# A change to a kernel

A Trainium2 kernel in raw Bass. Each change is traced through the code before it is run; then its result is given, and at the end why.

## The inputs

From the reference program:

~~~python
kernel_name = 'mk_prb_d1_jaxref_r8_0222c1'
~~~

The reference program's inputs, by name, type and shape:

~~~text
L0_attn_q_input: float32 [4, 512, 256]
L0_attn_Wq: float32 [256, 256]
L0_attn_bq: float32 [256]
L0_attn_Wk: float32 [16, 256]
L0_attn_bk: float32 [16]
L0_attn_Wv: float32 [16, 256]
L0_attn_bv: float32 [16]
L0_attn_Wo: float32 [256, 256]
L0_attn_bo: float32 [256]
L0_ffn_w_router: float32 [256, 32]
L0_ffn_corr_bias: float32 [32]
L0_ffn_gate_w: float32 [32, 256, 176]
L0_ffn_up_w: float32 [32, 256, 176]
L0_ffn_down_w: float32 [32, 176, 256]
L0_ffn_sh_gate_w: float32 [256, 352]
L0_ffn_sh_up_w: float32 [256, 352]
L0_ffn_sh_down_w: float32 [352, 256]
~~~

## The kernel

This version passes the check below. Parts that the changes do not touch are left out, as marked.

~~~python
from contextlib import ExitStack
import numpy as np
import concourse.bass as bass
from concourse import mybir
F32 = mybir.dt.float32
BF16 = mybir.dt.bfloat16
F16 = mybir.dt.float16
U32 = mybir.dt.uint32
I32 = mybir.dt.int32
ALU = mybir.AluOpType
ACT = mybir.ActivationFunctionType
AX = mybir.AxisListType.X
P = 128
B, T, D = 4, 512, 256
NTOK = B * T
NT = NTOK // P
IT = T // P
KC = D // P
NH, HD = 16, 16
E, M = 32, 176
# ... lines 21 to 28 stand in the diff
ROW = D + E
HUGE = 3e38
BIG = 1e30
EPS = 1e-5
SCALE = 0.25
ST_GROUP = 4
class Stream:
    def __init__(self, sem):
        self.sem, self.count, self.ops, self.seen = sem, 0, [], {}
    def __call__(self, op, after=(), signal=True):
        waits = []
        for token in after:
            if token is None:
                continue
            sem, value = token
            if self.seen.get(id(sem), 0) < value:
                self.seen[id(sem)] = value
                waits.append((sem, value))
        if signal:
            self.count += 1
        self.ops.append((waits, op, (self.sem, 1) if signal else None))
        return (self.sem, self.count) if signal else None
    def dma(self, op, sem, after=()):
        self(op, after, signal=False)
        sem[1] += 16
        self.ops[-1] = (self.ops[-1][0], op, (sem[0], 16))
        return (sem[0], sem[1])
    def wait(self, after):
        self(None, after, signal=False)
    def play(self, eng):
        for waits, op, inc in self.ops:
            for sem, value in waits:
                eng.wait_ge(sem, value)
            if op is not None:
# ... lines 63 to 70 stand in the diff
            return ctx.enter_context(nc.sbuf_tensor(name, shape, dt))
        def dsem(name):
            return [ctx.enter_context(nc.semaphore(name)), 0]
        weights = sb("weights", [P, E * WCOL])
        top = [EARLY * WCOL]
        def carve(shape, dt=F32, parts=P):
            n = int(np.prod(shape))
            words = (n * mybir.dt.size(dt) + 31) // 32 * 8
            v = weights[0:parts, top[0]:top[0] + words]
            top[0] += words
            if dt != F32:
                v = v.bitcast(dt)
            v = v[:, 0:n]
            names = "abcd"[:len(shape)]
            if len(shape) > 1:
                v = v.rearrange(f"p ({' '.join(names)}) -> p {' '.join(names)}",
                                **dict(zip(names, shape)))
# ... lines 88 to 115 stand in the diff
        var = carve([NT])
        scores = carve([NT, E])
        sfc = carve([NT, E + 2])
        pairs = carve([2, NT, G])
        gsum = carve([NT, G + 4])
        top8 = carve([NT, 8])
        gsel = carve([NT, G + 4])
        masked = carve([NT, E + 2])
        picked = carve([NT, E + 2])
        sel = carve([NT, E])
        selb = carve([NT, E], BF16)
        comb = carve([NT, E])
# ... lines 128 to 130 left out
        ends = carve([E])
        offs = carve([E])
        pos = carve([NT, E])
        pos8 = carve([NT, 8])
# ... lines 135 to 153 stand in the diff
        mrow = carve([3, P])
        mpart = carve([2, 3, P], BF16)
        lrec = carve([2, IT, ST_GROUP])
        xin = carve([NT, D])
        xin_flat = xin.rearrange("p t d -> p (t d)")
        pexp = [xin_flat[:, i * 2 * T:(i + 1) * 2 * T].rearrange("p (a b) -> p a b", a=2) for i in range(4)]
        NXN = 8
# ... lines 161 to 172 stand in the diff
            v = xflat[:, slot_at[0]:slot_at[0] + n]
            slot_at[0] += n
            return v
        NXG = 8
        xg = [slot_view(ROW) for _ in range(NXG)]
        xgT = [slot_view(D).rearrange("p (a b) -> p a b", a=KC) for _ in range(2)]
        sg = [slot_view(M) for _ in range(2)]
        hh = [slot_view(M) for _ in range(2)]
        hT = [slot_view(2 * P).rearrange("p (a b) -> p a b", a=2) for _ in range(2)]
        NY = 6
        ys = [attT[:, 0, D * i:D * i + D] for i in range(NY)]
        assert slot_at[0] <= KC * NTOK
        bank = ctx.enter_context(nc.psum_tensor("bank", [P, 8, 512], F32))
        rows_d = nc.dram_tensor("rows_d", [NTOK, ROW], F32).ap()
        q_d = nc.dram_tensor("q_d", [B, 3, D, T], BF16).ap()
        k_d = nc.dram_tensor("k_d", [B, 3, HD, T], BF16).ap()
# ... lines 189 to 204 stand in the diff
        huge = [pool(lambda e, v=v: e.memset(v, HUGE)) for v in (sfc, masked, gsum)][-1]
        zero = dve(lambda e: e.memset(zero_sb, 0.0))
        free = [None] * 8
        xnT_ready, xn_read, row_out = [], [None] * NXN, [None] * 4
        row_s = [dsem(f"row_s{i}") for i in range(4)]
        rstd_ready = [None] * (NT // 2)
        def statistics(g):
            for t in (2 * g, 2 * g + 1):
                st = dve(lambda e, t=t: e.bn_stats(stats[:, t, :], xin[:, t, :]), [x_in[g]])
                ag = dve(lambda e, t=t: e.bn_aggr(mv[:, t, :], stats[:, t, :]), [st])
            ve = pool(lambda e: e.tensor_scalar(rstd[:, 2 * g:2 * g + 2], mv[:, 2 * g:2 * g + 2, 1], EPS, None,
                                                ALU.add), [ag])
            rstd_ready[g] = pool(lambda e: e.tensor_tensor(rstd[:, 2 * g:2 * g + 2], rstd[:, 2 * g:2 * g + 2],
                                                           var[:, 2 * g:2 * g + 2], ALU.pow), [ve, power])
        def normalize(g):
            for t in (2 * g, 2 * g + 1):
                s = t % NXN
                nm = dve(lambda e, t=t, s=s: e.tensor_scalar(xn[:, s, :], xin[:, t, :], mv[:, t, 0:1],
                                                             rstd[:, t:t + 1], ALU.subtract, ALU.mult),
                         [rstd_ready[g], xn_read[s], row_out[g % 4]])
# ... lines 225 to 232 stand in the diff
                    bank[:, b, 0:D].rearrange("p (a b) -> p a b", a=KC)), [tr])
                xnT_ready.append(free[b])
            s = 2 * g % NXN
            row_out[g % 4] = act.dma(lambda e: e.dma_start(
# ... lines 237 to 247 stand in the diff
        proj_unit = [0]
        def project(b, c, q):
            rows = P if c < KC else HD
            for k in range(KC):
# ... lines 252 to 270 stand in the diff
            wrote_qk[b].append(parts_free[i])
        def stack(b):
            for r in range(6):
                sp.dma(lambda e, r=r: e.dma_start(
                    qs[b % 2][16 * r:16 * r + 16, :, :],
                    q_d[b, QP[r]].rearrange("(d h) t -> d h t", h=NH)), stk_s[b % 4],
                    wrote_qk[b] + [st_read[b - 2] if b >= 2 else None])
                stacked[b] = sp.dma(lambda e, r=r: e.dma_start(
                    ks[b % 2][16 * r:16 * r + 16, :], k_d[b, KP[r]]), stk_s[b % 4])
        values_ready, scored = [None] * 2, [None] * 2
        def values_and_logits(h):
            b = 6 + h
            for t in range(8 * h, 8 * h + 8):
# ... lines 284 to 290 stand in the diff
                v_sb[:, 8 * h:8 * h + 8, 0:HD], vr[:, :, 0:HD],
                bv_sb.unsqueeze(1).to_broadcast([P, 8, HD]), ALU.add), [mm, vones])
            free[b] = scored[h] = act(lambda e, h=h, vr=vr: e.activation(
                scores[:, 8 * h:8 * h + 8, :], vr[:, :, HD:HD + E], ACT.Sigmoid), [mm, values_ready[h]])
        tok = {}
        grp = sfc[:, :, 0:E].rearrange("p t (g k) -> p t g k", k=GE)
        def route_groups():
            cb_b = cb_sb.unsqueeze(1).to_broadcast([P, NT, E])
            prev = dve(lambda e: e.tensor_tensor(sfc[:, :, 0:E], scores, cb_b, ALU.add), scored + [huge])
            for n, (a, c) in enumerate(((0, 1), (0, 2), (0, 3), (1, 2), (1, 3), (2, 3))):
                dst = gsum[:, :, 0:G] if n == 0 else pairs[:, 0]
# ... lines 302 to 321 left out
        comb_s = dsem("comb_s")
# ... lines 323 to 329 left out
        def route_ranks():
# ... lines 331 to 333 left out
            for t in range(NT - 1):
                n = NT - 1 - t
                rk = pe(lambda e, t=t, n=n: e.matmul(
                    bank[:, 4, (t + 1) * E:].rearrange("p (t e) -> p t e", e=E), mask_sb[:, 4, :],
                    selb[:, t, :].unsqueeze(1).to_broadcast([P, n, E]), start=False, stop=True,
                    skip_group_check=True), signal=(n == 1))
            tot = pe(lambda e: e.matmul(bank[:, 5, :], mask_sb[:, 4, :], selb2, start=True, stop=True), [free[5]])
            c1 = free[5] = dve(lambda e: e.tensor_reduce(
                cnt, bank[:, 5, :].rearrange("p (t e) -> p e t", e=E), AX, ALU.add), [tot])
            tok["rank"] = free[4] = dve(lambda e: e.tensor_copy(
# ... lines 344 to 350 stand in the diff
                     [tok["ntile"]])
            c5 = dve(lambda e: e.tensor_reduce(offs, cmp_a, AX, ALU.add), [c4])
            c6 = tok["ends"] = dve(lambda e: e.tensor_tensor(ends, offs, ntile, ALU.add), [c5])
            tok["offs"] = dve(lambda e: e.tensor_scalar(offs, offs, float(P), 1.0, ALU.mult, ALU.add), [c6])
        def route_places():
            p1 = dve(lambda e: e.tensor_tensor(pos, pos, offs.unsqueeze(1).to_broadcast([P, NT, E]), ALU.add),
                     [tok["rank"], tok["offs"]])
            p2 = dve(lambda e: e.tensor_tensor(pos, pos, sel, ALU.mult), [p1])
            for t in range(NT):
                p3 = dve(lambda e, t=t: e.max(pos8[:, t, :], pos[:, t, :]), [p2])
            k6 = slice(0, TOPK)
            p4 = dve(lambda e: e.tensor_scalar(posu[:, :, k6], pos8[:, :, k6], -1.0, None, ALU.add), [p3])
            p5 = dve(lambda e: e.tensor_scalar(hiu[:, :, k6], posu[:, :, k6], 7, None, ALU.logical_shift_right), [p4])
            p6 = dve(lambda e: e.tensor_scalar(lou[:, :, k6], posu[:, :, k6], P - 1, None, ALU.bitwise_and), [p4])
            dve(lambda e: e.tensor_copy(hi[:, :, k6], hiu[:, :, k6]), [p5])
            tok["places"] = dve(lambda e: e.tensor_copy(lo[:, :, k6], lou[:, :, k6]), [p6])
        def route_experts():
# ... lines 368 to 389 stand in the diff
                                                start=(q == 0), stop=(q == NOH - 1)),
                        [tok["slot_marks"], tok["row_marks"], free[7]], signal=(q == NOH - 1))
            oh_read[0] = mm
            if b == 0:
                free[7] = dve(lambda e: e.tensor_copy(table, bank[:, 7, 0:P]), [mm])
            else:
                free[7] = dve(lambda e: e.tensor_tensor(table, bank[:, 7, 0:P], table, ALU.add), [mm, tok["table"]])
            tok["table"] = free[7]
        S_BANKS, O_BANK, X_BANK = (4, 5), 6, 7
        unit = [0]
        red = [None] * B
        def max_units(b):
# ... lines 402 to 406 left out
            def run(i, h0, nh):
# ... lines 408 to 410 left out
                for h in range(h0, h0 + nh):
# ... lines 412 to 415 left out
                    mm = pe(lambda e, o=o: e.matmul(
                        bank[:, sbk, o + w - P:o + w], mask_sb[:, 0, :], mask_sb[:, 1, :],
                        start=False, stop=True, skip_group_check=True), [masks_ready], signal=(h == h0 + nh - 1))
                red[b] = free[sbk] = dve(lambda e: e.tensor_reduce(
                    mx[:, b % 2, h0:h0 + nh, i],
                    bank[:, sbk, 0:nh * w].rearrange("p (h s) -> p h s", h=nh), AX, ALU.max),
                    [mm, max_read[b % 2]])
            return [lambda a=a: run(*a) for a in units]
        max_s = [dsem(f"max_s{i}") for i in range(2)]
        max_read, mpart_free, max_in = [None, None], [None, None], [None] * B
        def max_rows(b):
            i = b % 2
# ... lines 428 to 434 stand in the diff
            r1 = dve(lambda e: e.tensor_tensor(mrow[0:n, 1, :], mrow[0:n, 0, :], mpart[0:n, i, 0, :], ALU.subtract), [h1])
            m1 = dve(lambda e: e.tensor_copy(mpart[0:n, i, 1, :], mrow[0:n, 1, :]), [r1])
            l1 = dve(lambda e: e.tensor_tensor(mpart[0:n, i, 2, :], mrow[0:n, 1, :], mpart[0:n, i, 1, :], ALU.subtract), [m1])
            for j in range(3):
                mpart_free[i] = max_in[b] = sp.dma(lambda e, j=j: e.dma_start(
                    qs[i][96 + j:97 + j, :, :].rearrange("p h (i t) -> p (h i) t", t=P),
                    mpart[0:n, i, j, :]), max_s[i], [l1])
# ... lines 442 to 446 left out
        attT_ready = [None] * B
        def attend(b, between):
            i2 = b % 2
            def scores_of(g, j, pair):
                c0, w = j * P, T - j * P
                s2 = su[0] % 2
# ... lines 453 to 455 left out
                for k in range(2):
# ... lines 457 to 461 left out
                    mm = pe(lambda e, sbk=sbk: e.matmul(
# ... lines 463 to 470 left out
            places = 3 * len(steps) - 9
            at = [0, 0]
# ... lines 473 to 494 left out
            heads_out(b, *turned)
            for half in range(2):
                xb = 6 + half
                for i in range(2 * half, 2 * half + 2):
# ... lines 499 to 505 stand in the diff
            att_free[0] = tr
            attT_ready[b] = free[7]
        att_done = [None]
        def value(b, g, j, made):
            c0, w = j * P, T - j * P
            for k in range(ST_GROUP):
                px, ex = made[k // 2]
                mm = pe(lambda e, k=k, px=px: e.matmul(
                    bank[32 * k:32 * k + 32, O_BANK, c0:T], v_sb[:, b * IT + j, :],
                    pexp[px][:, k % 2, 0:w], start=(j == 0), stop=True, skip_group_check=True),
                    [ex, values_ready[1], free[O_BANK]], signal=(k == ST_GROUP - 1))
            for px, _ in made:
                p_free[px] = mm
            if j < IT - 1:
                return None
            s = g % 2
            free[O_BANK] = act(lambda e: e.copy(o_sb[:, s, :], bank[:, O_BANK, :]), [mm, o_free[s]])
            return g, free[O_BANK]
        def heads_out(b, g, copied):
# ... lines 525 to 531 stand in the diff
            d1 = dve(lambda e: e.tensor_scalar(lrec[:, s], o4[:, :, :, HD], 1.0 / BIG, None, ALU.max), [tr])
            d2 = dve(lambda e: e.reciprocal(lrec[:, s], lrec[:, s]), [d1])
            att_done[0] = free[X_BANK] = dve(lambda e: e.tensor_tensor(
                att[:, :, g * 64:g * 64 + 64].rearrange("p i (h c) -> p i h c", h=ST_GROUP),
                o4[:, :, :, 0:HD], lrec[:, s].unsqueeze(3).to_broadcast([P, IT, ST_GROUP, HD]), ALU.mult),
                [d2, att_free[0]])
        def pieces(*calls):
# ... lines 539 to 551 stand in the diff
                out.append(f)
                upto = len(b) * (i + 1) // len(a)
                out += b[j:upto]
                j = upto
            return out
        statistics(0)
        for g in range(2):
            statistics(g + 1)
            normalize(g)
        for c in range(KC + 1):
# ... lines 562 to 568 stand in the diff
            normalize(g)
        for f in merged(max_units(0), pieces(*[(project, 1, c, 6 + c % 2) for c in range(KC + 1)], (stack, 1),
                                             (values_and_logits, 0), (values_and_logits, 1),
# ... lines 572 to 575 left out
        route_top(gsum, gsel, "gsum", 0)
        LEAD = 4
        extra = {
# ... lines 579 to 588 stand in the diff
                between = extra[b][:LEAD] + merged(max_units(b + 1), extra[b][LEAD:]) + pieces((max_rows, b + 1))
            else:
                between = extra[b]
            attend(b, between)
            if b + 2 < B:
                stack(b + 2)
        table_ready, rows_full, experts = tok["table"], tok["rows_full"], tok["experts"]
        acc_init = tok["acc_init"]
        t1 = dve(lambda e: e.tensor_scalar(gidx[:, :], table, -1.0, 0.0, ALU.add, ALU.max), [table_ready])
        t2 = dve(lambda e: e.tensor_scalar(tabm[:, 0], table, 0.0, col_sb[:, 1:2], ALU.is_equal, ALU.mult), [t1])
        t3 = dve(lambda e: e.tensor_scalar(tabm[:, 1], table, -1.0, None, ALU.add), [t2])
# ... lines 600 to 665 stand in the diff
        def slot_a(i):
            s, s2 = i % NXG, i % 2
# ... lines 668 to 676 stand in the diff
            gb = 2 + s2
            expert_of(pe, i, "pe")
            for k in range(KC):
                mm = pe(lambda e, k=k, i=i: e.matmul(
                    bank[:, gb, 0:2 * M], xgT[s2][:, k, :],
                    wflat[:, bass.ds(regs["pe", i] * WCOL + k * 2 * M, 2 * M)],
                    start=(k == 0), stop=(k == KC - 1)), [cp, free[gb]] + loaded + [experts], signal=(k == KC - 1))
            xT_free[s2] = mm
            sa = act(lambda e: e.activation(sg[s2], bank[:, gb, 0:M], ACT.Silu), [mm, sg_free[s2]])
            hm = dve(lambda e: e.tensor_tensor(hh[s2], sg[s2], bank[:, gb, M:2 * M], ALU.mult), [sa, hh_free[s2]])
            sg_free[s2] = free[gb] = hm
            return hm
        def slot_c(i, hm):
            s2 = i % 2
# ... lines 691 to 697 stand in the diff
                     [tr, hT_free[s2]])
            free[hb] = cp
            return cp
        def slot_d(i, cp):
            s, s2, y = i % NXG, i % 2, i % NY
            yb = 6 + s2
            for k in range(2):
                mm = pe(lambda e, k=k, i=i: e.matmul(
                    bank[:, yb, 0:D], hT[s2][0:MC, k, :],
                    wflat[0:MC, bass.ds(regs["pe", i] * WCOL + GU + k * D, D)],
                    start=(k == 0), stop=(k == 1)), [cp, free[yb]], signal=(k == 1))
            hT_free[s2] = mm
# ... lines 710 to 716 stand in the diff
            y_free[y] = pool.dma(lambda e, i=i: e.indirect_dma_start(
                out=acc_d[a][:, :], out_offset=bass.IndirectOffsetOnAxis(ap=sidx[:, i:i + 1], axis=0),
                in_=ys[y], in_offset=None, compute_op=ALU.add), y_s[y], [yw] + added[a])
            added[a] = [y_free[y]]
        A, Bq, Cq = {}, {}, {}
        for i in range(NSLOT + 3):
            if i + AHEAD < NSLOT:
                gather(i + AHEAD)
# ... lines 725 to 732 left out
        f_s = [dsem(f"f_s{i}") for i in range(4)]
        o_s = [dsem(f"o_s{i}") for i in range(4)]
        done = []
        last_mm = [(pe.sem, pe.count)]
        for c in range(4):
            fin = [weights[:, (2 * c + a) * 4 * D:(2 * c + a + 1) * 4 * D].rearrange("p (t d) -> p t d", d=D)
                   for a in range(2)]
            rows = slice(c * 4 * P, (c + 1) * 4 * P)
# ... lines 741 to 743 left out
            ad = dve(lambda e, f=fin: e.tensor_tensor(f[0], f[0], f[1], ALU.add), [ld])
            done.append(sp.dma(lambda e, f=fin, r=rows: e.dma_start(
                out[r, :].rearrange("(t p) d -> p t d", p=P), f[0]), o_s[c], [ad]))
        sp.wait(done)
        block = ctx.enter_context(nc.Block())
        block.sync(sp.play)
        block.scalar(act.play)
        block.vector(dve.play)
        block.gpsimd(pool.play)
# ... lines 753 to 758 stand in the diff
    masks = np.ones((P, 5, P), np.float32)
    masks[:, 0] = np.eye(P)
    masks[:, 1] = np.where(p[None, :] < p[:, None], 0.0, -BIG)
    masks[:, 2] = masks[:, 1].T
    masks[:, 3] = p[:, None] < p[None, :]
    jc = np.broadcast_to(np.arange(NT, dtype=np.float32) * P, (P, E, NT))
    ltri = np.broadcast_to((np.arange(E)[None, :] < np.arange(E)[:, None]).astype(np.float32), (P, E, E))
    col = np.zeros((P, 4), np.float32)
    col[:, 0] = p
    col[:, 1] = NTOK + 1 + p
    iota = np.broadcast_to(p.astype(np.float16), (P, P))
    return dict(ident=ident, masks=masks, jc=jc, ltri=ltri, col=col, iota=iota)
def kernel(**inputs):
    import concourse.bacc as bacc
    from concourse.bass_utils import run_bass_kernel_spmd
# ... lines 774 to 793 stand in the diff
            for k, v in arrays.items()]
    y = nc.dram_tensor("out_y", (NTOK, D), F32, kind="ExternalOutput").ap()
    build(nc, *args, y)
    r = run_bass_kernel_spmd(nc, [arrays], core_ids=[0])
    return r.results[0]["out_y"].reshape(B, T, D)
~~~

## The check

Each version is built for the chip and then run in the instruction-level simulator with its race detector on. The run must end, and the outputs must be finite and agree with the reference within bounds. A version can fail by a data race, a semaphore race, a deadlock, NaN or inf, wrong values, a read of memory that it has not written, or a refusal by the build. The simulator fills memory that was never written with NaN and refuses most reads of bytes that still belong to an earlier tile.

## Change 1, to the kernel above

~~~diff
--- before.py
+++ after.py
@@ -21,8 +21,11 @@
 MC = M // 2
 G, GE = 8, 4
 TOPK, TOPG = 6, 4
-EARLY = 3
-LATE2 = 28
+EARLY = 4
+MID = EARLY + 4
+PIECES = 6
+NPB = 3
+NHB, NOB = 5, 9
 WCOL = KC * 2 * M + 2 * D
 GU = KC * 2 * M
 NSLOT = (NTOK * TOPK) // P + E - 1
@@ -63,8 +66,7 @@
                 ins = op(eng)
                 if inc:
                     ins.then_inc(*inc)
-def build(nc, x, wq, wk, wvr, wo, bq, bk, bv, bo, cb, wts, sgu, sdn,
-          ident, masks, jc, ltri, col, iota, out):
+def build(nc, x, first, proj, tables, iota, shared, sdn, wts, out):
     ctx = ExitStack()
     with ctx:
         def sb(name, shape, dt=F32):
@@ -88,28 +90,26 @@
             return v
         xnT = sb("xnT", [P, KC, NTOK])
         attT = sb("attT", [P, KC, NTOK])
-        sgu_sb = sb("sgu_sb", [P, KC, 4 * M])
+        def parted(whole, shapes):
+            at, views = 0, []
+            for shape in shapes:
+                n = int(np.prod(shape))
+                v = whole[:, at:at + n]
+                views.append(v.rearrange("p (a b) -> p a b", b=shape[-1]) if len(shape) > 1 else v)
+                at += n
+            assert at == whole.shape[1]
+            return views
+        first_sb = sb("first_sb", [P, P + 4])
+        id_sb, col_sb = parted(first_sb, ((P,), (4,)))
+        shared_sb = sb("shared_sb", [P, D + KC * D + KC * 4 * M])
+        bo_sb, wo_sb, sgu_sb = parted(shared_sb, ((D,), (KC, D), (KC, 4 * M)))
         sdn_sb = sb("sdn_sb", [MC, 4, D])
-        id_sb = sb("id_sb", [P, P])
-        bo_sb = sb("bo_sb", [P, D])
-        wo_sb = sb("wo_sb", [P, KC, D])
-        col_sb = sb("col_sb", [P, 4])
+        sh_act = sb("sh_act", [MC, 2, T])
         gidx = sb("gidx", [P, P], U32)
         sidx = sb("sidx", [P, P], U32)
         erow = sb("erow", [1, P], I32)
-        wq_sb = carve([KC, D])
-        wk_sb = carve([KC, HD])
-        wvr_sb = carve([KC, HD + E])
-        bq_sb = carve([2])
-        bk_sb = carve([1])
-        bv_sb = carve([HD])
-        cb_sb = carve([E])
-        mask_sb = carve([5, P], BF16)
-        jc_sb = carve([E, NT])
-        ltri_sb = carve([E, E])
-        iota_sb = carve([P], F16)
-        zero_sb = carve([D])
-        masks32 = carve([5, P])
+        tables_sb = carve([E * NT + E * E + 5 * P])
+        jc_sb, ltri_sb, masks32 = parted(tables_sb, ((E, NT), (E, E), (5, P)))
         stats = carve([NT, 6])
         mv = carve([NT, 2])
         rstd = carve([NT])
@@ -135,19 +135,25 @@
         posu = carve([NT, 8], U32)
         hiu = carve([NT, 8], U32)
         lou = carve([NT, 8], U32)
-        hi = carve([NT, 8])
-        lo = carve([NT, 8])
         ecmp = carve([E])
         ecol = carve([2])
+        assert top[0] >= MID * WCOL
+        mask_sb = carve([5, P], BF16)
+        iota_sb = carve([P], F16)
+        zero_sb = carve([D])
+        proj_sb = carve([KC * D + KC * HD + KC * (HD + E) + KC + 1 + HD + E])
+        wq_sb, wk_sb, wvr_sb, bq_sb, bk_sb, bv_sb, cb_sb = parted(
+            proj_sb, ((KC, D), (KC, HD), (KC, HD + E), (KC,), (1,), (HD,), (E,)))
         table = carve([P])
         tokid = carve([NT])
         tabm = carve([2, P])
+        hi = carve([NT, 8])
+        lo = carve([NT, 8])
         NOH = IT * TOPK
         oh = carve([NOH, 2, P], F16)
         v_sb = carve([NT, 2 * HD])
-        q32 = carve([2, T])
-        r32 = carve([2, T])
-        parts_sb = carve([2, 3, T], BF16)
+        q32 = carve([NPB, T])
+        parts_sb = carve([NPB, 3, T], BF16)
         qs = [carve([NH, T], BF16) for _ in range(2)]
         ks = [carve([T], BF16) for _ in range(2)]
         mx = carve([2, NH, IT])
@@ -161,12 +167,13 @@
         xn = carve([NXN, D])
         o_sb = xn[:, 0:4, :].rearrange("p (a b) d -> p a (b d)", a=2)
         att = xn[:, 4:8, :]
-        assert top[0] <= E * WCOL, (top[0] - E * WCOL)
-        top[0] = LATE2 * WCOL
-        sh_act = carve([2, T])
-        sh_h = carve([4, T])
-        ores = carve([2, D])
-        assert top[0] <= E * WCOL
+        assert top[0] <= E * WCOL, top[0] - E * WCOL
+        top[0] = EARLY * WCOL
+        hidden = [carve([T]) for _ in range(NHB)]
+        ores = [carve([D]) for _ in range(NOB)]
+        assert top[0] <= MID * WCOL
+        last_hidden = [attT[:, 1, 0:T], attT[:, 1, T:2 * T], attT[:, 1, 2 * T:3 * T], attT[:, 0, 0:T]]
+        last_ores = [attT[:, 0, T + i * D:T + (i + 1) * D] for i in range(IT)]
         slot_at = [0]
         xflat = xnT[:, :, :].rearrange("p a b -> p (a b)")
         def slot_view(n):
@@ -189,16 +196,15 @@
         acc_d = [nc.dram_tensor(f"acc_d{i}", [NTOK + P, D], F32).ap() for i in range(2)]
         sems = {n: ctx.enter_context(nc.semaphore(n)) for n in ("pe_s", "act_s", "dve_s", "pool_s", "sp_s")}
         pe, act, dve, pool, sp = (Stream(sems[n]) for n in ("pe_s", "act_s", "dve_s", "pool_s", "sp_s"))
-        const_s, const2_s = dsem("const_s"), dsem("const2_s")
-        x_s = [dsem(f"x_s{i}") for i in range(8)]
-        x_v = x.rearrange("(g t p) d -> g p t d", t=2, p=P)
-        x_in = [sp.dma(lambda e, g=g: e.dma_start(xin[:, 2 * g:2 * g + 2, :], x_v[g]), x_s[g]) for g in range(8)]
-        for dst, src in ((id_sb[:, :], ident), (wq_sb, wq), (bq_sb, bq), (wk_sb, wk), (bk_sb[0:HD, :], bk),
-                         (wvr_sb, wvr), (bv_sb, bv), (cb_sb, cb), (col_sb[:, :], col)):
-            consts = act.dma(lambda e, d=dst, s=src: e.dma_start(d, s), const_s)
-        for dst, src in ((masks32, masks), (jc_sb, jc), (ltri_sb, ltri), (iota_sb, iota),
-                         (bo_sb[:, :], bo), (wo_sb[:, :, :], wo), (sgu_sb[:, :, :], sgu), (sdn_sb[:, :, :], sdn)):
-            consts2 = act.dma(lambda e, d=dst, s=src: e.dma_start(d, s), const2_s)
+        x_v = x.rearrange("(t p) d -> p t d", p=P)
+        x_in = [None] * (NT // 2)
+        for n, (t0, t1) in enumerate(((0, 2), (2, 4), (4, 8), (8, 12), (12, 16))):
+            landed = sp.dma(lambda e, t0=t0, t1=t1: e.dma_start(xin[:, t0:t1, :], x_v[:, t0:t1, :]), dsem(f"x_s{n}"))
+            x_in[t0 // 2:t1 // 2] = [landed] * ((t1 - t0) // 2)
+        first_in, proj_in, tables_in, iota_in, shared_in, sdn_in = [
+            act.dma(lambda e, d=dst, s=src: e.dma_start(d, s), dsem(f"const_s{n}"))
+            for n, (dst, src) in enumerate(((first_sb[:, :], first), (proj_sb, proj), (tables_sb, tables),
+                                            (iota_sb, iota), (shared_sb[:, :], shared), (sdn_sb[:, :, :], sdn)))]
         power = pool(lambda e: e.memset(var, -0.5))
         vones = pool(lambda e: e.memset(v_sb, 1.0))
         kones = [dve(lambda e, i=i: e.memset(ks[i][96:128, :], 1.0)) for i in range(2)]
@@ -225,8 +231,8 @@
                 b = t % 4
                 for k in range(KC):
                     tr = pe(lambda e, s=s, k=k, b=b: e.transpose(bank[:, b, k * P:(k + 1) * P],
-                                                                 xn[:, s, k * P:(k + 1) * P], id_sb[:, :]),
-                            [nm, consts, free[b]], signal=(k == KC - 1))
+                                                                 xn[:, s, k * P:(k + 1) * P], id_sb),
+                            [nm, first_in, free[b]], signal=(k == KC - 1))
                 xn_read[s] = tr
                 free[b] = act(lambda e, t=t, b=b: e.copy(
                     xnT[:, :, t * P:(t + 1) * P],
@@ -237,11 +243,11 @@
                 rows_d[2 * g * P:(2 * g + 2) * P, 0:D].rearrange("(t p) d -> p t d", p=P),
                 xn[:, s:s + 2, :]), row_s[g % 4], [nm])
         init_s = dsem("init_s")
-        w_s = [dsem(f"w_s{i}") for i in range(3)]
-        qk_s = [dsem(f"qk_s{i}") for i in range(2)]
+        w_s = dsem("w_early_s")
+        qk_s = [dsem(f"qk_s{i}") for i in range(NPB)]
         stk_s = [dsem(f"stk_s{i}") for i in range(4)]
         stacked = [None] * B
-        parts_free = [None, None]
+        parts_free, q32_free = [None] * NPB, [None] * NPB
         QP, KP = (0, 0, 1, 1, 0, 2), (0, 1, 0, 1, 2, 0)
         st_read = [None] * B
         wrote_qk = [[] for _ in range(B)]
@@ -252,19 +258,20 @@
                 w = wq_sb[:, k, c * P:(c + 1) * P] if c < KC else wk_sb[:, k, :]
                 mm = pe(lambda e, w=w, k=k: e.matmul(
                     bank[0:rows, q, :], w, xnT[:, k, b * T:(b + 1) * T], start=(k == 0), stop=(k == KC - 1)),
-                    [xnT_ready[4 * b + 3], consts, free[q]], signal=(k == KC - 1))
-            i = proj_unit[0] % 2
+                    [xnT_ready[4 * b + 3], proj_in, free[q]], signal=(k == KC - 1))
+            i = proj_unit[0] % NPB
+            subtract = dve if b == 0 else pool
             proj_unit[0] += 1
             bias = bq_sb[:, c:c + 1] if c < KC else bk_sb[0:HD, 0:1]
             free[q] = q1 = dve(lambda e: e.tensor_scalar(
                 q32[0:rows, i, :], bank[0:rows, q, :], bias, SCALE if c < KC else 1.0, ALU.add, ALU.mult),
-                [mm, parts_free[i]])
+                [mm, proj_in, q32_free[i]])
             h1 = act(lambda e: e.copy(parts_sb[0:rows, i, 0, :], q32[0:rows, i, :]), [q1, parts_free[i]])
-            r1 = pool(lambda e: e.tensor_tensor(r32[0:rows, i, :], q32[0:rows, i, :], parts_sb[0:rows, i, 0, :],
-                                                ALU.subtract), [h1, parts_free[i]])
-            m1 = act(lambda e: e.copy(parts_sb[0:rows, i, 1, :], r32[0:rows, i, :]), [r1])
-            l1 = pool(lambda e: e.tensor_tensor(parts_sb[0:rows, i, 2, :], r32[0:rows, i, :],
-                                                parts_sb[0:rows, i, 1, :], ALU.subtract), [m1])
+            r1 = subtract(lambda e: e.tensor_tensor(q32[0:rows, i, :], q32[0:rows, i, :],
+                                                    parts_sb[0:rows, i, 0, :], ALU.subtract), [h1])
+            m1 = act(lambda e: e.copy(parts_sb[0:rows, i, 1, :], q32[0:rows, i, :]), [r1])
+            q32_free[i] = l1 = subtract(lambda e: e.tensor_tensor(
+                parts_sb[0:rows, i, 2, :], q32[0:rows, i, :], parts_sb[0:rows, i, 1, :], ALU.subtract), [m1])
             dst = q_d[b, :, c * P:(c + 1) * P, :] if c < KC else k_d[b]
             parts_free[i] = sp.dma(lambda e: e.dma_start(
                 dst.rearrange("a p t -> p a t"), parts_sb[0:rows, i, :, :]), qk_s[i], [l1])
@@ -284,7 +291,7 @@
                 for k in range(KC):
                     mm = pe(lambda e, t=t, k=k, b=b: e.matmul(
                         bank[:, b, (t % 8) * 48:(t % 8) * 48 + 48], xnT[:, k, t * P:(t + 1) * P], wvr_sb[:, k, :],
-                        start=(k == 0), stop=(k == KC - 1)), [xnT_ready[t], consts, free[b]],
+                        start=(k == 0), stop=(k == KC - 1)), [xnT_ready[t], proj_in, free[b]],
                         signal=(k == KC - 1))
             vr = bank[:, b, 0:384].rearrange("p (t c) -> p t c", t=8)
             values_ready[h] = dve(lambda e, h=h, vr=vr: e.tensor_tensor(
@@ -344,7 +351,7 @@
                 pos, bank[:, 4, :].rearrange("p (t e) -> p t e", e=E)), [rk])
             ca = cmp_a[:, :, 0:NT]
             c2 = dve(lambda e: e.tensor_tensor(ca, cnt.unsqueeze(2).to_broadcast([P, E, NT]), jc_sb, ALU.is_gt),
-                     [c1, consts2])
+                     [c1, tables_in])
             tok["ntile"] = dve(lambda e: e.tensor_reduce(ntile, ca, AX, ALU.add), [c2])
         def route_offsets():
             c4 = dve(lambda e: e.tensor_tensor(cmp_a, ltri_sb, ntile.unsqueeze(1).to_broadcast([P, E, E]), ALU.mult),
@@ -368,22 +375,23 @@
             e1 = dve(lambda e: e.tensor_scalar(ecmp, ends, col_sb[:, 0:1], None, ALU.is_le), [tok["ends"]])
             e2 = dve(lambda e: e.tensor_reduce(ecol[:, 0:1], ecmp, AX, ALU.add), [e1])
             e3 = dve(lambda e: e.tensor_scalar(ecol[:, 1:2], ecol[:, 0:1], float(E - 1), None, ALU.min), [e2])
-            e4 = pe(lambda e: e.matmul(bank[0:1, 5, 0:P], ecol[:, 1:2], id_sb[:, :], start=True, stop=True),
+            e4 = pe(lambda e: e.matmul(bank[0:1, 5, 0:P], ecol[:, 1:2], id_sb, start=True, stop=True),
                     [e3, free[5]])
             tok["experts"] = free[5] = dve(lambda e: e.tensor_copy(erow[:, :], bank[0:1, 5, 0:P]), [e4])
-        for t in range(NT):
-            tk = dve(lambda e, t=t: e.tensor_scalar(tokid[:, t:t + 1], col_sb[:, 0:1], float(t * P + 1), None,
-                                                    ALU.add), [consts])
         oh_read = [None]
+        def token_numbers():
+            for t in range(NT):
+                tok["numbers"] = dve(lambda e, t=t: e.tensor_scalar(
+                    tokid[:, t:t + 1], col_sb[:, 0:1], float(t * P + 1), None, ALU.add), [first_in])
         def one_hots(b, rows):
             for q in rows:
                 t, k = b * IT + q // TOPK, q % TOPK
                 tok["slot_marks"] = pool(lambda e, q=q, t=t, k=k: e.tensor_scalar(
                     oh[:, q, 0, :], iota_sb, hi[:, t, k:k + 1], None, ALU.is_equal),
-                    [tok["places"], oh_read[0], consts2])
+                    [tok["places"], oh_read[0], iota_in])
                 tok["row_marks"] = dve(lambda e, q=q, t=t, k=k: e.tensor_scalar(
                     oh[:, q, 1, :], iota_sb, lo[:, t, k:k + 1], tokid[:, t:t + 1], ALU.is_equal, ALU.mult),
-                    [tk, tok["places"], oh_read[0], consts2])
+                    [tok["numbers"], tok["places"], oh_read[0], iota_in])
         def table_part(b):
             for q in range(NOH):
                 mm = pe(lambda e, q=q: e.matmul(bank[:, 7, 0:P], oh[:, q, 1, :], oh[:, q, 0, :],
@@ -428,7 +436,7 @@
             n = NH * IT
             cl = dve(lambda e: e.tensor_scalar(mx[:, i], mx[:, i], -BIG / 10, -1.0, ALU.max, ALU.mult), [red[b]])
             tr = pe(lambda e: e.transpose(bank[0:n, X_BANK, 0:P], mx[:, i].rearrange("p h i -> p (h i)"),
-                                          id_sb[:, :]), [cl, free[X_BANK]])
+                                          id_sb), [cl, free[X_BANK]])
             max_read[i] = tr
             m0 = free[X_BANK] = dve(lambda e: e.tensor_copy(mrow[0:n, 0, :], bank[0:n, X_BANK, 0:P]), [tr])
             h1 = dve(lambda e: e.tensor_copy(mpart[0:n, i, 0, :], mrow[0:n, 0, :]), [m0, mpart_free[i]])
@@ -499,7 +507,7 @@
                     for c in range(KC):
                         tr = pe(lambda e, i=i, c=c, xb=xb: e.transpose(
                             bank[:, xb, ((i % 2) * KC + c) * P:((i % 2) * KC + c + 1) * P],
-                            att[:, i, c * P:(c + 1) * P], id_sb[:, :]), [att_done[0], free[xb]])
+                            att[:, i, c * P:(c + 1) * P], id_sb), [att_done[0], free[xb]])
                 free[xb] = act(lambda e, half=half, xb=xb: e.copy(
                     attT[:, :, b * T + half * 2 * P:b * T + (half + 1) * 2 * P].rearrange("p c (i t) -> p i c t", t=P),
                     bank[:, xb, :].rearrange("p (i c t) -> p i c t", i=2, c=KC)), [tr])
@@ -525,7 +533,7 @@
             s = g % 2
             for i in range(IT):
                 tr = pe(lambda e, i=i: e.transpose(bank[:, X_BANK, i * P:(i + 1) * P],
-                                                   o_sb[:, s, i * P:(i + 1) * P], id_sb[:, :]),
+                                                   o_sb[:, s, i * P:(i + 1) * P], id_sb),
                         [copied, free[X_BANK]], signal=(i == IT - 1))
             o_free[s] = tr
             o4 = bank[:, X_BANK, :].rearrange("p (i h c) -> p i h c", i=IT, h=ST_GROUP)
@@ -539,13 +547,59 @@
             return [lambda f=f, args=args: f(*args) for f, *args in calls]
         def table_pieces(b):
             return pieces(*[(one_hots, b, range(q, q + 4)) for q in range(0, NOH, 4)], (table_part, b))
+        acc_s = [dsem(f"acc_s{i}") for i in range(4)]
+        act_free, hidden_ready, down_done, stored = [None, None], {}, [None] * B, [None] * NT
+        gu_unit = [0]
+        after_routing = []
+        def routing_done():
+            after_routing.extend([(e.sem, e.count) for e in (pe, act, dve, pool)] + [tok["rows_full"]])
+        def gate_up(b, c, pb):
+            for up in range(2):
+                for k in range(KC):
+                    mm = pe(lambda e, up=up, k=k: e.matmul(
+                        bank[0:MC, pb + up, :], sgu_sb[:, k, up * 2 * M + c * MC:up * 2 * M + (c + 1) * MC],
+                        xnT[:, k, b * T:(b + 1) * T], start=(k == 0), stop=(k == KC - 1)),
+                        [free[pb + up], shared_in], signal=(k == KC - 1))
+            s = gu_unit[0] % 2
+            gu_unit[0] += 1
+            n = b * 4 + c
+            if b < B - 1:
+                h, released = hidden[n % NHB], [down_done[(n - NHB) // 4] if n >= NHB else None]
+            else:
+                h, released = last_hidden[c], [down_done[(0, 1, 2, 0)[c]]]
+            sa = act(lambda e: e.activation(sh_act[:, s, :], bank[0:MC, pb, :], ACT.Silu), [mm, act_free[s]])
+            free[pb] = sa
+            hm = dve(lambda e: e.tensor_tensor(h[0:MC, :], sh_act[:, s, :], bank[0:MC, pb + 1, :], ALU.mult),
+                     [sa] + released + after_routing)
+            act_free[s] = free[pb + 1] = hm
+            hidden_ready[n] = (h, hm)
+        def down(b, i, ob):
+            t = b * IT + i
+            for c in range(4):
+                h, ready = hidden_ready[4 * b + c]
+                pe(lambda e, c=c, h=h: e.matmul(
+                    bank[:, ob, 0:D], h[0:MC, i * P:(i + 1) * P], sdn_sb[:, c, :],
+                    start=(c == 0), stop=False), [ready, free[ob], sdn_in], signal=False)
+            for k in range(KC):
+                mm = pe(lambda e, k=k: e.matmul(
+                    bank[:, ob, 0:D], attT[:, k, t * P:(t + 1) * P], wo_sb[:, k, :],
+                    start=False, stop=(k == KC - 1)), [attT_ready[b]], signal=(k == KC - 1))
+            if i == IT - 1:
+                down_done[b] = mm
+            if b < B - 1:
+                r, released = ores[t % NOB], [stored[t - NOB] if t >= NOB else None]
+            else:
+                r, released = last_ores[i], [down_done[B - 2]]
+            a1 = free[ob] = dve(lambda e: e.tensor_tensor(r, bank[:, ob, 0:D], bo_sb, ALU.add),
+                                [mm, shared_in] + released + after_routing)
+            stored[t] = pool.dma(lambda e: e.dma_start(acc_d[0][t * P:(t + 1) * P, :], r), acc_s[t % 4], [a1])
         def start_accumulators():
             sp.dma(lambda e: e.dma_start(acc_d[1][0:NTOK, :], x), init_s)
             for a in range(2):
                 tok["acc_init"] = sp.dma(lambda e, a=a: e.dma_start(acc_d[a][NTOK:NTOK + P, :], zero_sb),
                                          init_s, [zero])
         def early_weights():
-            sp.dma(lambda e: e.dma_start(weights[:, 0:EARLY * WCOL], wts[:, 0:EARLY * WCOL]), w_s[0])
+            sp.dma(lambda e: e.dma_start(weights[:, 0:EARLY * WCOL], wts[:, 0:EARLY * WCOL]), w_s)
         def merged(a, b):
             out, j = [], 0
             for i, f in enumerate(a):
@@ -562,7 +616,7 @@
             project(0, c, 6 + c % 2)
         stack(0)
         statistics(3)
-        masks_ready = act(lambda e: e.copy(mask_sb, masks32), [consts2])
+        masks_ready = act(lambda e: e.copy(mask_sb, masks32), [tables_in])
         for g in range(2, NT // 2):
             if g + 2 < NT // 2:
                 statistics(g + 2)
@@ -579,10 +633,11 @@
             0: pieces((route_top, gsum, gsel, "gsum", 1), (route_mask,), (route_top, masked, picked, "masked", 0),
                       (route_top, masked, picked, "masked", 1), (route_combine,),
                       *[(project, 2, c, X_BANK) for c in range(KC + 1)]),
-            1: pieces((route_ranks,), (route_offsets,), (route_places,), (route_experts,),
+            1: pieces((route_ranks,), (route_offsets,), (route_places,), (route_experts,), (routing_done,),
+                      (token_numbers,),
                       *[(project, 3, c, X_BANK) for c in range(KC + 1)]),
             2: table_pieces(0) + table_pieces(1),
-            3: table_pieces(2) + table_pieces(3),
+            3: merged(table_pieces(2) + table_pieces(3), pieces(*[(gate_up, 0, c, 4) for c in range(3)])),
         }
         for b in range(B):
             if b + 1 < B:
@@ -600,66 +655,49 @@
         indices = dve(lambda e: e.tensor_tensor(sidx[:, :], tabm[:, 0], tabm[:, 1], ALU.add), [t3])
         quiet = [(s.sem, s.count) for s in (pe, act, dve, pool)] + [
             rows_full, acc_init] + parts_free + row_out + mpart_free
-        sp.dma(lambda e: e.dma_start(weights[:, EARLY * WCOL:LATE2 * WCOL], wts[:, EARLY * WCOL:LATE2 * WCOL]),
-               w_s[1], quiet)
-        acc_s = [dsem(f"acc_s{i}") for i in range(2)]
-        act_free, h_free = [None, None], None
-        out_free = [None, None]
-        for b in range(B):
-            for c in range(4):
-                for up in range(2):
-                    pb = up + 2 * (c % 2)
-                    for k in range(KC):
-                        mm = pe(lambda e, c=c, up=up, k=k, b=b, pb=pb: e.matmul(
-                            bank[0:MC, pb, :], sgu_sb[:, k, up * 2 * M + c * MC:up * 2 * M + (c + 1) * MC],
-                            xnT[:, k, b * T:(b + 1) * T], start=(k == 0), stop=(k == KC - 1)),
-                            [free[pb], quiet[1], quiet[2]], signal=(k == KC - 1))
-                s = c % 2
-                sa = act(lambda e, s=s, pb=pb: e.activation(sh_act[0:MC, s, :], bank[0:MC, pb - 1, :], ACT.Silu),
-                         [mm, act_free[s]] + quiet)
-                free[pb - 1] = sa
-                hm = dve(lambda e, s=s, c=c, pb=pb: e.tensor_tensor(
-                    sh_h[0:MC, c, :], sh_act[0:MC, s, :], bank[0:MC, pb, :], ALU.mult), [sa, h_free] + quiet)
-                act_free[s] = free[pb] = hm
-            for i in range(IT):
-                t = b * IT + i
-                r, ob = t % 2, 4 + t % 2
-                for c in range(4):
-                    pe(lambda e, c=c, i=i, ob=ob: e.matmul(
-                        bank[:, ob, 0:D], sh_h[0:MC, c, i * P:(i + 1) * P], sdn_sb[:, c, :],
-                        start=(c == 0), stop=False), [hm, free[ob]], signal=False)
-                for k in range(KC):
-                    mm = pe(lambda e, k=k, t=t, ob=ob: e.matmul(
-                        bank[:, ob, 0:D], attT[:, k, t * P:(t + 1) * P], wo_sb[:, k, :],
-                        start=False, stop=(k == KC - 1)), [attT_ready[b]], signal=(k == KC - 1))
-                h_free = mm
-                a1 = free[ob] = dve(lambda e, r=r, ob=ob: e.tensor_tensor(
-                    ores[:, r, :], bank[:, ob, 0:D], bo_sb[:, :], ALU.add), [mm, out_free[r]] + quiet)
-                out_free[r] = act.dma(lambda e, r=r, t=t: e.dma_start(acc_d[0][t * P:(t + 1) * P, :], ores[:, r, :]),
-                                     acc_s[r], [a1])
-        sh_done = mm
-        late2 = sp.dma(lambda e: e.dma_start(weights[:, LATE2 * WCOL:], wts[:, LATE2 * WCOL:]), w_s[2],
-                       [sh_done] + out_free)
-        loaded = [(w_s[0][0], 16), (w_s[1][0], 16), late2]
+        cuts = [MID + (E - MID) * i // PIECES for i in range(PIECES + 1)]
+        loaded = [(w_s[0], 16)]
+        for i, (e0, e1) in enumerate(zip(cuts, cuts[1:])):
+            loaded.append(sp.dma(lambda e, a=e0 * WCOL, b=e1 * WCOL: e.dma_start(weights[:, a:b], wts[:, a:b]),
+                                 dsem(f"w_late_s{i}"), quiet if i < 2 else [loaded[i - 1]]))
+        AHEAD = 4
         g_s = [dsem(f"g_s{i}") for i in range(NXG)]
         y_s = [dsem(f"y_s{i}") for i in range(NY)]
         gathered, xg_free = [None] * NSLOT, [None] * NXG
-        added = [out_free + [acc_init], [acc_init]]
         def gather(i):
             s = i % NXG
             gathered[i] = pool.dma(lambda e, i=i, s=s: e.indirect_dma_start(
                 out=xg[s], out_offset=None, in_=rows_d[:, :],
                 in_offset=bass.IndirectOffsetOnAxis(ap=gidx[:, i:i + 1], axis=0)),
-                g_s[s], [xg_free[s], indices, rows_full, sh_done] + row_out)
+                g_s[s], [xg_free[s], indices, rows_full, xnT_read] + row_out)
+        for c in range(3, 4):
+            gate_up(0, c, 0)
+        for b in range(B):
+            if b + 1 < B:
+                gate_up(b + 1, 0, 2)
+            for i in range(IT):
+                down(b, i, 6 + i % 2)
+                if b + 1 < B and i == 0:
+                    gate_up(b + 1, 1, 0)
+            if b + 1 < B:
+                gate_up(b + 1, 2, 2)
+                gate_up(b + 1, 3, 0)
+            if b == B - 2:
+                late2 = sp.dma(lambda e: e.dma_start(
+                    weights[:, EARLY * WCOL:MID * WCOL], wts[:, EARLY * WCOL:MID * WCOL]), dsem("w_mid_s"),
+                    [down_done[b]] + stored[:(B - 1) * IT])
+                loaded.append(late2)
+                xnT_read = (pe.sem, pe.count)
+                for i in range(AHEAD):
+                    gather(i)
+        sh_done = down_done[B - 1]
         regs = {}
         def expert_of(s, i, name, emax=E - 1):
             def load(e, i=i):
                 regs[name, i] = e.value_load(erow[0:1, i:i + 1], min_val=0, max_val=emax)
             s.ops.append(([], lambda e, f=load: f(e), None))
         y_free = [None] * NY
-        AHEAD = 4
-        for i in range(AHEAD):
-            gather(i)
+        added = [stored + [acc_init], [acc_init]]
         xT_free, sg_free, hh_free, hT_free = [None] * 2, [None] * 2, [None] * 2, [None] * 2
         wflat = weights
         stage = {}
@@ -668,9 +706,9 @@
             tb = s2
             for k in range(KC):
                 tr = pe(lambda e, k=k: e.transpose(bank[:, tb, k * P:(k + 1) * P], xg[s][:, k * P:(k + 1) * P],
-                                                   id_sb[:, :]), [gathered[i], free[tb]], signal=(k == KC - 1))
+                                                   id_sb), [gathered[i], free[tb]], signal=(k == KC - 1))
             free[tb] = cp = act(lambda e: e.copy(xgT[s2], bank[:, tb, 0:D].rearrange("p (a b) -> p a b", a=KC)),
-                                [tr, xT_free[s2], sh_done])
+                                [tr, xT_free[s2], xnT_read])
             return tr, cp
         def slot_b(i, cp):
             s2 = i % 2
@@ -691,7 +729,7 @@
             hb = 4 + s2
             for k in range(2):
                 tr = pe(lambda e, k=k: e.transpose(bank[0:MC, hb, k * P:(k + 1) * P],
-                                                   hh[s2][:, k * MC:(k + 1) * MC], id_sb[:, :]),
+                                                   hh[s2][:, k * MC:(k + 1) * MC], id_sb),
                         [hm, free[hb]], signal=(k == 1))
             hh_free[s2] = tr
             cp = dve(lambda e: e.tensor_copy(hT[s2][0:MC], bank[0:MC, hb, 0:2 * P].rearrange("p (a b) -> p a b", a=2)),
@@ -710,7 +748,7 @@
             expert_of(dve, i, "dve")
             dve.ops.append(([], lambda e: None, None))
             yw = dve(lambda e, i=i: e.tensor_scalar(ys[y], bank[:, yb, 0:D], xg[s][:, bass.ds(regs["dve", i] + D, 1)],
-                                                    None, ALU.mult), [mm, y_free[y], experts, sh_done])
+                                                    None, ALU.mult), [mm, y_free[y], experts, sh_done] + (stored[-IT:] if i < NY else []))
             free[yb] = yw
             xg_free[s] = yw
             a = i % 2
@@ -753,6 +791,8 @@
         block.tensor(pe.play)
 def chunked(a, k):
     return np.ascontiguousarray(a.reshape(k, a.shape[0] // k, -1).transpose(1, 0, 2))
+def side_by_side(*parts):
+    return np.concatenate([p.reshape(P, -1) for p in parts], 1)
 def constants():
     p = np.arange(P)
     ident = np.eye(P, dtype=np.float32)
@@ -774,20 +814,23 @@
     a = {k.removeprefix("L0_").removeprefix("attn_").removeprefix("ffn_"): np.asarray(v) for k, v in inputs.items()}
     def rows(v):
         return np.broadcast_to(v, (P, v.shape[0]))
-    wq = a["Wq"].reshape(NH, HD, D).transpose(1, 0, 2).reshape(D, D)
-    bq = a["bq"].reshape(NH, HD).T.reshape(KC, P).T
     gu = np.stack([a["gate_w"], a["up_w"]], 2).reshape(E, KC, P, 2 * M).transpose(2, 0, 1, 3).reshape(P, E, GU)
     dn = a["down_w"].reshape(E, 2, MC, D).transpose(2, 0, 1, 3).reshape(MC, E, 2 * D)
     dn = np.concatenate([dn, np.zeros((P - MC, E, 2 * D), dn.dtype)], 0)
     wts = np.concatenate([gu, dn], 2).reshape(P, E * WCOL)
+    c = constants()
     arrays = dict(
         x=a["q_input"].reshape(NTOK, D),
-        wq=chunked(wq.T, KC), wk=chunked(a["Wk"].T, KC),
-        wvr=chunked(np.concatenate([a["Wv"].T, a["w_router"]], 1), KC),
-        wo=chunked(a["Wo"].T, KC), bq=bq, bk=a["bk"].reshape(HD, 1), bv=rows(a["bv"]), bo=rows(a["bo"]),
-        cb=rows(a["corr_bias"]), wts=wts,
-        sgu=chunked(np.concatenate([a["sh_gate_w"], a["sh_up_w"]], 1), KC), sdn=chunked(a["sh_down_w"], 4),
-        **constants())
+        first=side_by_side(c["ident"], c["col"]),
+        proj=side_by_side(chunked(a["Wq"].reshape(NH, HD, D).transpose(1, 0, 2).reshape(D, D).T, KC),
+                          chunked(a["Wk"].T, KC),
+                          chunked(np.concatenate([a["Wv"].T, a["w_router"]], 1), KC),
+                          a["bq"].reshape(NH, HD).T.reshape(KC, P).T,
+                          np.tile(a["bk"], P // HD), rows(a["bv"]), rows(a["corr_bias"])),
+        tables=side_by_side(c["jc"], c["ltri"], c["masks"]), iota=c["iota"],
+        shared=side_by_side(rows(a["bo"]), chunked(a["Wo"].T, KC),
+                            chunked(np.concatenate([a["sh_gate_w"], a["sh_up_w"]], 1), KC)),
+        sdn=chunked(a["sh_down_w"], 4), wts=wts)
     arrays = {f"in_{k}": np.ascontiguousarray(v) for k, v in arrays.items()}
     nc = bacc.Bacc("TRN2", target_bir_lowering=False, num_devices=1)
     args = [nc.dram_tensor(k, v.shape, mybir.dt.from_np(v.dtype), kind="ExternalInput").ap()
~~~

### Trace

1. Hunks in order.
 - Constants: EARLY 3 to 4, MID = 8, PIECES 6, NPB 3, `NHB, NOB = 5, 9`; LATE2 goes.
 - `build` arguments and constants packed through `parted` into first_sb, proj_sb, tables_sb, shared_sb.
 - Carve order: mask_sb, iota_sb, zero_sb, proj_sb, hi, lo moved past MID; r32 gone; q32 and parts_sb have NPB slots.
 - `hidden` and `ores` overlay [EARLY, MID); `last_hidden` and `last_ores` overlay attT.
 - Loads: x in 5 DMAs, constants in 6, each with its own semaphore.
 - `project`: in-place residual, on DVE when b is 0 and on Pool otherwise.
 - Waits renamed to first_in, proj_in, tables_in, iota_in; tokid filled in `token_numbers`.
 - New `gate_up`, `down`, `routing_done`; `gate_up(0, 0..2)` merged into batch 3 attention.
 - Late weights in PIECES DMAs plus w_mid_s; gathers moved earlier; `added`, `xnT_read` and the slot_d wait changed; host packing changed.

2. Space in `weights`. WCOL = 2*352+512 = 1216, so EARLY*WCOL = 4864, MID*WCOL = 9728, E*WCOL = 38912 words. The overlay is 5*512 + 9*256 = 4864 words, exactly four experts, so `assert top[0] <= MID * WCOL` holds. The main carve depends on lines 128 to 130, left out; if these are cnt, ntile and an [E, E] cmp_a, the total is near 38800 of 38912. The margin is small but positive on that reading, and `ecol` ends near 13608, above 9728.

3. Packing. first is 128+4; proj is 512+32+96+2+1+16+32 = 691; tables is 512+1024+640 = 2176; shared is 256+512+1408 = 2176. Each `side_by_side` lists its parts in the order of the matching `parted`. bk is tiled to 128 rows, and rows 0..15 hold bk. Consistent.

4. Does `project` lose an order by reusing q32 in place? h1 reads q32 after q1; r1 waits `[h1]`; m1 waits `[r1]`; l1 waits `[m1]`; the next q1 on slot i waits `q32_free[i]`, which is l1. parts_sb is rewritten first by h1, which waits `parts_free[i]`, and r1, m1, l1 chain behind it. Units 0, 1, 2 take slots 0, 1, 2, and unit 3 returns to slot 0 with both tokens set. No gap.

5. Does a hidden or ores write hit live routing data? The overlay covers tables, stats, scores, sfc and part of picked. The users printed all finish by `route_experts`; `routing_done` then records the counts of pe, act, dve and pool plus rows_full, and both hm and a1 add `after_routing`. Attention uses mask_sb, which lies past MID. Covered.

6. Does a write into attT meet a live reader? `last_hidden[c]` waits `down_done[(0, 1, 2, 0)[c]]`. c=0 is emitted at the start of loop b=2 (down_done[0] set), c=1 after down(2,0) (down_done[1] set), c=2 and 3 after the whole i loop (down_done[2] and [0] set). Those match the batches whose columns are overwritten. `last_ores` waits down_done[2], and the columns are T to 3T of k=0, batches 1 and 2. `ys` wait sh_done and `stored[-IT:]`. All tokens exist when their lists are built.

7. Gathers into xnT: `xnT_read = (pe.sem, pe.count)` is taken after gate_up(3, 2) and gate_up(3, 3) are emitted, so it covers the last xnT reader. Fine.

8. The same question for the hidden ring: `h, released = hidden[n % NHB], [down_done[(n - NHB) // 4] if n >= NHB else None]`. Is `down_done` filled when it is read? It is assigned only under `if i == IT - 1:`, so down_done[b] is None until down(b, 3) has been emitted. Walk the loop at b=0:
 - earlier: gate_up(0, 0..3), n = 0..3, write hidden[0..3]; hidden_ready[0] = (hidden[0], hm0);
 - gate_up(1, 0, 2): n = 4, hidden[4], no release needed;
 - down(0, 0, 6): reads hidden[0..3]; i is 0, so down_done[0] stays None;
 - `if b + 1 < B and i == 0: gate_up(b + 1, 1, 0)`: n = 5, slot 5 % 5 = 0, released = [down_done[0]] = [None];
 - down(0, 1), down(0, 2), down(0, 3) follow, each with c=0 reading hidden[0].

9. Does another wait order hm of n=5? `Stream.__call__` does `if token is None: continue`, so the release vanishes. hm waits sa and after_routing; sa waits the gate_up(1, 1) matmul. On PE that matmul follows down(0, 0) but precedes down(0, 1..3). The remaining PE reads of hidden[0] wait `[ready, free[ob], sdn_in]`. ready is hm0, long past. For down(0, 1), free[7] is an earlier use of bank 7. For down(0, 2), free[6] is a1 of t=0, emitted on DVE before hm of n=5. For down(0, 3), free[7] is a1 of t=1, emitted after that hm, so this read is ordered after the overwrite and takes batch 1 data. Down(0, 1) and down(0, 2) are not ordered with the DVE write at all. As the Trainium skill's architecture page states, engines run in parallel and order only through semaphores.

10. So hidden[0], rows 0..87, 512 columns, is written by DVE while PE reads it for tokens 128..383 of batch 0 with no edge between them, and tokens 384..511 certainly read the wrong block. A correction on scope: only c=0 is affected at b=0, since n=6 and n=7 are emitted after the i loop, with down_done[0] set. At b=1, n=9 takes slot 4, last n=4 of batch 1, and (9-5)//4 = 1 gives down_done[1], again None after down(1, 0). The fault repeats.

11. acc_s: `acc_s[t % 4]` has DMAs t and t+4 possibly in flight together, since a1(4) does not wait stored[0]. a1(9) waits acc_s[0] >= 16, which increments of DMA 4 could help meet. The DMA page of the Trainium skill warns of exactly this: two DMAs in flight sharing one semaphore can pass a wait early. Whether the check counts it is less sure, and it lies in batch 2, later than step 9.

12. Deadlock: every token refers to an operation emitted earlier in build order, so no cycle is formed by the printed waits. New operands are legal: PE writes PSUM, and Pool subtracts SBUF only.

13. Weighing. The hidden[0] overwrite is certain from the emission order, and its first unordered pair, DVE hm of n=5 against PE down(0, 1), comes before the acc_s waits. Wrong values would follow, but the race detector should report the unordered pair first. A data race is forecast, with the semaphore sharing second.

Verdict before the run: it fails with a data race (chance of passing: 4 in 100).

### Result

The version failed with a data race.

~~~text
RaceCondition: Single-core race (core 0)
WRITE(weights) without proper synchronization with prior op READ(weights) which is PE instruction #1613, but this WRITE is only synchronized with PE instructions through #1612.
Prior Instruction I-8368 :  PE Matmult out=[dt.float32@bank_set+3584:[[4096, 128], [1, 256]]] in=[dt.float32@sdn_sb_set:[[1024, 88], [1, 256]], dt.float32@weights_set+4992:[[38912, 88], [1, 128]]] start_tensor_calc=True stop_tensor_calc=False tile_size=(128, 128) tile_position=(0, 0) 
Current Instruction I-2271 : DVE TensorTensor wait:S[act_s]>=201 out=[dt.float32@weights_set+4864:[[38912, 88], [1, 512]]] in=[dt.float32@sh_act_set+512:[[1024, 88], [1, 512]], dt.float32@bank_set+512:[[4096, 88], [1, 512]]] op=AluOpType.mult  update:S[dve_s]++1
~~~

## Trying a fix

Steps 8 to 10 found it: `weights_set+4864` is `hidden[0]`, written by hm of n=5, and I-8368 reads offset 4992 into bank 7, so it is down(0, 1). A sixth slot makes each early release a finished batch. Step 11's sharing of `acc_s` also needs mending.

~~~diff
--- before.py
+++ after.py
@@ -26,5 +26,5 @@
 PIECES = 6
 NPB = 3
-NHB, NOB = 5, 9
+NHB, NOB = 6, 7
 WCOL = KC * 2 * M + 2 * D
 GU = KC * 2 * M
@@ -548,5 +548,5 @@
         def table_pieces(b):
             return pieces(*[(one_hots, b, range(q, q + 4)) for q in range(0, NOH, 4)], (table_part, b))
-        acc_s = [dsem(f"acc_s{i}") for i in range(4)]
+        acc_s = [dsem(f"acc_s{i}") for i in range(NT)]
         act_free, hidden_ready, down_done, stored = [None, None], {}, [None] * B, [None] * NT
         gu_unit = [0]
@@ -593,5 +593,5 @@
             a1 = free[ob] = dve(lambda e: e.tensor_tensor(r, bank[:, ob, 0:D], bo_sb, ALU.add),
                                 [mm, shared_in] + released + after_routing)
-            stored[t] = pool.dma(lambda e: e.dma_start(acc_d[0][t * P:(t + 1) * P, :], r), acc_s[t % 4], [a1])
+            stored[t] = pool.dma(lambda e: e.dma_start(acc_d[0][t * P:(t + 1) * P, :], r), acc_s[t], [a1])
         def start_accumulators():
             sp.dma(lambda e: e.dma_start(acc_d[1][0:NTOK, :], x), init_s)
~~~

Now n=5 takes unused slot 5; n=8 and n=9 replace batch 0 blocks, with `down_done[0]` set, and n=10 follows down(1, 3). The overlay stays 6*512 + 7*256 = 4864 words. Sixteen store semaphores leave no later DMA to fill a count, at twelve more semaphores. A fault in the later slot loop, which the first run may not have reached, is the main remaining risk; a pass is likely. Chance of passing: 84 in 100.

The patched version passed the check.

The run confirms that both edits together pass; the patched version was not run on a chip. The patch cures the fault and keeps `gate_up(b + 1, 1, 0)` beside the `down` calls. It gives up two ores slots, so before batch 3, a1 of t waits for the store of t - 7 instead of t - 9, and takes twelve more semaphores. The `acc_s` edit was not tested alone. No other printed place needs mending.

## Why change 1 failed

The rule comes from the code: a release token is read when the call is emitted, and a None is skipped. The Trainium skill's architecture page adds that engines order only through semaphores. In the passing kernel, `h_free = mm` was set before the next batch's writes were emitted.

A chip would be harmed (not run): `down(0, 3, 7)` waits on a DVE add queued behind the overwrite, so it reads batch 1 data.

The trace in hindsight. Steps 8 and 9 decided it, naming the exact pair in the message. Their recounts agree, n = 9 repeating the gap in slot 4 included. Step 2 leaned on left-out lines 128 to 130; under its assumption the carve does sum to 38800.

Step 11's doubt is not settled by any run: the first stopped on the data race, and the patched version shares no store semaphore. By the rule for counted waits, the doubt was sound: the increment of DMA 4 is ordered neither after the wait on `stored[0]` nor after the increments of DMA 0. With `acc_s[t]`, each store has its own semaphore, which also serves the wait of `late2` on `stored[:(B - 1) * IT]`.

To carry over. When work of the next batch is interleaved into a loop, check for each buffer it reuses that the token of its last reader has been assigned at the point of the call, or that another wait orders the write after that reader, since a None token is silently skipped here. A None token is harmless where the slot has no earlier user.
